# A change to a kernel

A Trainium2 kernel in Tile for eight cores. Each change is traced through the code before it is run; then its result is given, and at the end why.

## The inputs

From the reference program:

~~~python
kernel_name = 'mk_macaron_d1_jaxref_r8_a60bdd'
~~~

The reference program's inputs, by name, type and shape, before any split over the cores:

~~~text
L0_attn_x: bfloat16 [1, 2048, 128]
L0_attn_wq: bfloat16 [128, 128]
L0_attn_w_down: bfloat16 [128, 64]
L0_attn_wk_up: bfloat16 [64, 128]
L0_attn_wv_up: bfloat16 [64, 128]
L0_attn_wo: bfloat16 [128, 128]
L0_ffn_in_proj_w: bfloat16 [384, 128]
L0_ffn_in_proj_b: bfloat16 [384]
L0_ffn_out_proj_w: bfloat16 [128, 128]
L0_ffn_out_proj_b: bfloat16 [128]
L0_ffn_ln1_g: bfloat16 [128]
L0_ffn_ln1_b: bfloat16 [128]
L0_ffn_ln2_g: bfloat16 [128]
L0_ffn_ln2_b: bfloat16 [128]
L0_ffn_wg: bfloat16 [128, 8]
L0_ffn_w1: bfloat16 [8, 128, 512]
L0_ffn_b1: bfloat16 [8, 512]
L0_ffn_w2: bfloat16 [8, 512, 128]
L0_ffn_b2: bfloat16 [8, 128]
~~~

## The kernel

This version passes the check below. Lines that stand in the diff are not repeated here, as marked.

~~~python
import numpy as np
import ml_dtypes
import concourse.bass as bass
from concourse import mybir
from contextlib import ExitStack
BF = mybir.dt.bfloat16
F32 = mybir.dt.float32
U32 = mybir.dt.uint32
ALU = mybir.AluOpType
AF = mybir.ActivationFunctionType
ALL = [list(range(8))]
CORES = ("core_a", "core_b", "hbm")
SCALE = float(1.0 / np.sqrt(np.float32(8.0)))
def input_shard_spec():
    return {
        "L0_ffn_w1": (CORES, None, None),
        "L0_ffn_w2": (CORES, None, None),
        "L0_ffn_b1": (CORES, None),
        "L0_ffn_b2": (CORES, None),
    }
def _shared_table():
# ... lines 22 to 49 stand in the diff
    I = {k.replace("L0_ffn_", "").replace("L0_attn_", "a_"): v for k, v in ins.items()}
    out = outs[0]
    bf = ml_dtypes.bfloat16
    shared_d = nc.inline_tensor(_shared_table().astype(bf), name="shared_tab")
    core_d = nc.inline_tensor(_core_table().astype(bf), name="core_tab")
    with ExitStack() as es:
        wp = es.enter_context(tc.sbuf_pool(name="wp", bufs=1))
        sp = es.enter_context(tc.sbuf_pool(name="sp", bufs=2))
        pp = es.enter_context(tc.sbuf_pool(name="pp", bufs=6))
        psS = es.enter_context(tc.psum_pool(name="psS", bufs=3))
        psA = es.enter_context(tc.psum_pool(name="psA", bufs=1))
        psM = es.enter_context(tc.psum_pool(name="psM", bufs=1))
        def W(shape, dt=BF, name=None):
            return wp.tile(shape, dt, name=name)
        def M(dt=F32, wide=True):
            n = 512 if dt == F32 else 1024
# ... lines 66 to 113 stand in the diff
        mhalf = W([128, 1], F32, "mhalf")
        nc.vector.memset(mhalf[:], -0.5)
        ones = W([128, 128], BF, "ones")
        nc.vector.memset(ones[:], 1.0)
        onesH = W([128, 4, 32], BF, "onesH")
        nc.vector.memset(onesH[:], 0.0)
        for hh in range(4):
            nc.vector.memset(onesH[:, hh, 8 * hh : 8 * hh + 8], 1.0)
        ident32 = W([128, 128], F32, "ident32")
# ... lines 123 to 128 stand in the diff
        Kall = [W([128, 8, 128], BF, f"K{a}") for a in range(2)]
        Vall = [W([128, 8, 128], BF, f"V{a}") for a in range(2)]
        Fall = [W([64, 8, 2, 128], BF, f"F{a}") for a in range(2)]
        nc.vector.memset(b12all[:], 0.0)
        for f in range(2):
            for a in range(2):
                nc.vector.memset(Call[f][a][:], 0.0)
        shared_outs = [W12all, b12all, *Call[0], *Call[1], *Kall, *Vall, *Fall]
        cc = es.enter_context(
# ... lines 138 to 154 stand in the diff
        nc.vector.tensor_copy(owT[:], owT_p[:, 0:128])
        wf_p = M()
        nc.tensor.matmul(wf_p[:, 0:128], wv_s[:], owT[:], start=True, stop=True)
        G = W([128, 128], F32, "G")
        nc.vector.tensor_tensor(G[:], wf_p[:, 0:128], ident32[:], op=ALU.add)
        M1_p = M()
# ... lines 161 to 235 stand in the diff
                if shadow:
                    nc.vector.tensor_copy(o, i)
                else:
                    nc.scalar.copy(o, i)
            xT_p = m(BF if idn is ident else F32)
# ... lines 241 to 255 stand in the diff
            nT_p = m()
            nc.tensor.transpose(nT_p[:, 0:128], n1[:], ident32[:])
# ... lines 258 to 264 stand in the diff
            mx = sp.tile([128, 8], F32, name="mx")
# ... lines 266 to 277 stand in the diff
            y1 = sp.tile([128, 128], F32, name="y1")
            nc.gpsimd.tensor_tensor(y1[:], n1[:], g1b, op=ALU.mult)
# ... lines 280 to 292 stand in the diff
                nc.tensor.matmul(P[:, 0:512], yTb[:], W12all[:, 4 * h : 4 * h + 4, :].rearrange("p e k -> p (e k)"), start=True, stop=False)
                nc.tensor.matmul(P[:, 0:512], ones[:], b12all[:, 4 * h : 4 * h + 4, :].rearrange("p e k -> p (e k)"), start=False, stop=True)
                nc.vector.tensor_tensor(
                    pm[:, 4 * h : 4 * h + 4, :],
                    P[:, 0:512].rearrange("p (e k) -> p e k", e=4),
                    oh[:, 4 * h : 4 * h + 4].unsqueeze(2).to_broadcast([128, 4, 128]),
                    op=ALU.mult,
                )
                yield
            osel_p = m()
            for e in range(8):
                nc.tensor.matmul(osel_p[:, 0:128], ident, pm[:, e, :], start=e == 0, stop=e == 7)
            if shadow:
                osel = sp.tile([128, 128], F32, name="osel")
                nc.vector.tensor_copy(osel[:], osel_p[:, 0:128])
                osel = osel[:]
            else:
# ... lines 310 to 319 stand in the diff
            gk = sp.tile([128, 1], F32, name="gk")
            nc.vector.tensor_tensor(gk[:], keep[:], gate[:], op=ALU.mult)
# ... lines 322 to 328 stand in the diff
            yield
# ... lines 330 to 336 stand in the diff
            m3, r3 = stats(x1[a][:], "3", shadow)
            xn = sp.tile([128, 128], BF, name="xn")
            nc.vector.tensor_scalar(xn[:], x1[a][:], m3, r3, op0=ALU.subtract, op1=ALU.mult)
            xT_p = m(BF)
            nc.tensor.transpose(xT_p[:, 0:128], xn[:], ident)
            xnT = sp.tile([128, 128], BF, name="xnT")
            nc.vector.tensor_copy(xnT[:], xT_p[:, 0:128])
            yield
            qk_p = m()
            for w in range(4):
                nc.tensor.matmul(qk_p[:, w * 128 : w * 128 + 128], wqk[:, w, :], xnT[:], start=True, stop=True)
            cs_ = ct[:, a * 256 : a * 256 + 256]
            abk = sp.tile([128, 256], F32, name="abk")
            nc.vector.tensor_tensor(abk[:], qk_p[:, 0:256], cs_, op=ALU.mult)
            kx = sp.tile([128, 128], BF, name="kx")
            nc.vector.tensor_tensor(kx[:], abk[:, 0:128], abk[:, 128:256], op=ALU.add)
# ... lines 353 to 360 stand in the diff
            nc.tensor.matmul(v_p[:, 0:128], xnT[:], wvv[:], start=True, stop=True)
            v = sp.tile([128, 128], BF, name="v")
            if shadow:
                nc.vector.tensor_copy(v[:], v_p[:, 0:128])
# ... lines 365 to 383 stand in the diff
            blocks = [(b, j, h) for b in range(a + 1) for j in range(4) for h in range(2)]
            units = []
            two = []
            for blk in blocks:
# ... lines 388 to 429 stand in the diff
                    where[(blk, g)] = P[:, q // per, (q % per) * n : (q % per) * n + n]
            def pv(blk):
                b, j, h = blk
                j0 = j if b == a else 0
                for which in range(2):
# ... lines 435 to 441 stand in the diff
                                src,
                                start=not started and which == 0 and hh == 0,
                                stop=blk == blocks[-1] and which == 1 and hh == 3,
                                skip_group_check=True,
                            )
                started.append(blk)
            lag = 3
            for n in range(len(units) + lag):
                if n < len(units):
                    qk(units[n])
                if n >= lag:
                    for blk in units[n - lag][3]:
                        pv(blk)
                fill()
            R = sp.tile([128, 128], F32, name="R")
            nc.vector.reciprocal(R[:], acc[:, 1, :])
            On = sp.tile([128, 128], BF, name="On")
            nc.vector.tensor_tensor(
                On[:].rearrange("p (i j two) -> p j i two", j=4, two=2),
                acc[:, 0, :].rearrange("p (j i two) -> p j i two", j=4, two=2),
                R[:].rearrange("p (j i two) -> p j i two", j=4, two=2),
# ... lines 463 to 474 stand in the diff
        def chain(*gens):
            for g in gens:
                yield from g
        def zipped(g0, g1, lead):
            n = 0
            for _ in g0:
# ... lines 481 to 494 stand in the diff
~~~

## The check

Each version is built for the chip and then run in the instruction-level simulator with its race detector on. The run must end, and the outputs must be finite and agree with the reference within bounds. A version can fail by a data race, a semaphore race, a deadlock, NaN or inf, wrong values, a read of memory that it has not written, or a refusal by the build. The simulator fills memory that was never written with NaN and refuses most reads of bytes that still belong to an earlier tile. Tile gives a tile its slot at its first write; tiles of one tag take their slots in the order in which the code first writes them, while other ready work may be reordered; a deadlock over slots is found when the kernel is built.

## Change 1, to the kernel above

~~~diff
--- before.py
+++ after.py
@@ -22,28 +22,32 @@
     p = np.arange(128)
     ident = np.eye(128)
     center = np.eye(128) - 1.0 / 128
-    j = p // 2 % 4
-    before = ((j[:, None] == j[None]) & (p[:, None] < p[None])).astype(float)
-    page = (j[:, None] == np.arange(4)[None]).astype(float)
-    head = ((p[:, None] // 8) % 4 == np.arange(4)[None]).astype(float)
+    both = []
+    for j in (p % 4, p // 2 % 4):
+        both.append(((j[:, None] == j[None]) & (p[:, None] < p[None])).astype(float))
+        both.append((j[:, None] == np.arange(4)[None]).astype(float))
+    perm = np.zeros((128, 128))
+    perm[p, p // 8 * 8 + p % 4 * 2 + p // 4 % 2] = 1
+    head = (p[:, None] // 8 % 8 == np.arange(8)[None]).astype(float)
     iota = np.tile(np.arange(8.0), (128, 1))
-    return np.concatenate([ident, center, before, page, head, iota], 1).astype(np.float32)
+    return np.concatenate([ident, center, both[0], both[2], perm, both[1], both[3], head, iota], 1).astype(np.float32)
 def _core_table():
     p = np.arange(128)
     inv = 1.0 / 10000.0 ** (np.arange(0, 8, 2, dtype=np.float32) / 8)
     freq = inv[(p % 8) // 2]
-    out = np.zeros((8, 128, 768), np.float32)
+    out = np.zeros((8, 128, 896), np.float32)
     for c in range(8):
         for a in range(2):
-            tok = ((4 * a + p // 2 % 4) * 256 + 32 * c + p // 8 * 2 + p % 2).astype(np.float32)
+            tok = ((4 * a + p % 4) * 256 + 32 * c + p // 4).astype(np.float32)
             ang = (tok[None] * freq[:, None]).astype(np.float32)
             out[c, :, a * 256 : a * 256 + 128] = np.cos(ang)
             out[c, :, a * 256 + 128 : a * 256 + 256] = np.sin(ang)
         out[c, 0, 512:640] = np.where(p // 16 > c, -30000.0, 0.0)
-        jj = p // 2 % 4
-        for r in range(8):
-            for j in range(4):
-                out[c, r * 4 + j, 640:768] = (j < jj) | ((j == jj) & (r < c))
+        out[c, 64, 512:640] = out[c, 0, 512:640]
+        for f, jj in enumerate((p % 4, p // 2 % 4)):
+            for r in range(8):
+                for j in range(4):
+                    out[c, r * 4 + j, 640 + 128 * f : 768 + 128 * f] = (j < jj) | ((j == jj) & (r < c))
     return out
 def kernel(tc, ins, outs):
     nc = tc.nc
@@ -66,48 +70,48 @@
             if wide:
                 return psS.tile([128, 2 * n], dt, name="S", tag="S")
             return psM.tile([128, n], dt, name="m", tag="m")
+        sh = W([128, 664], BF, "sh")
+        nc.scalar.dma_start(out=sh[:], in_=shared_d[:, :])
+        ident, center, perm = sh[:, 0:128], sh[:, 128:256], sh[:, 512:640]
+        before = sh[:, 256:384], sh[:, 384:512]
+        page = sh[:, 640:644], sh[:, 644:648]
+        head, iota = sh[:, 648:656], sh[:, 656:664]
+        wv_s, ow_s = W([128, 128], BF, "wv_s"), W([128, 128], BF, "ow_s")
+        nc.scalar.dma_start(out=ow_s[:], in_=I["out_proj_w"][:, :])
+        nc.scalar.dma_start(out=wv_s[:], in_=I["in_proj_w"][256:384, :])
+        w1_s, w2_s = W([128, 512], BF, "w1_s"), W([128, 4, 128], BF, "w2_s")
+        nc.scalar.dma_start(out=w1_s[:], in_=I["w1"][0])
+        nc.scalar.dma_start(out=w2_s[:], in_=I["w2"][0].rearrange("(f p) k -> p f k", p=128))
         nc.scalar.preload_act_table_set("natural_log_exp_and_others")
-        sh = W([128, 400], BF, "sh")
-        nc.sync.dma_start(out=sh[:], in_=shared_d[:, :])
-        ident, center, before = sh[:, 0:128], sh[:, 128:256], sh[:, 256:384]
-        page, head, iota = sh[:, 384:388], sh[:, 388:392], sh[:, 392:400]
-        wv_s, ow_s = W([128, 128], BF, "wv_s"), W([128, 128], BF, "ow_s")
-        nc.sync.dma_start(out=ow_s[:], in_=I["out_proj_w"][:, :])
-        nc.sync.dma_start(out=wv_s[:], in_=I["in_proj_w"][256:384, :])
         pid = nc.sync.partition_id()
-        xv = I["a_x"][0].rearrange("(a j r i two) d -> r a two i j d", a=2, r=8, i=16, two=2)
+        xv = I["a_x"][0].rearrange("(a j r i) d -> r a i j d", a=2, r=8, i=32)
         x_in = []
         for a in range(2):
             t = W([128, 128], BF, f"x{a}")
-            for two in range(2):
-                half = t[:].rearrange("(n two) d -> two n d", two=2)[two]
-                nc.sync.dma_start(out=half, in_=xv[bass.ds(pid, 1), a, two])
+            nc.sync.dma_start(out=t[:], in_=xv[bass.ds(pid, 1), a])
             x_in.append(t)
-        ct = W([128, 768], BF, "ct")
+        ct = W([128, 896], BF, "ct")
         nc.sync.dma_start(out=ct[:], in_=core_d[bass.ds(pid, 1)].rearrange("o p f -> (o p) f"))
-        maskK, prior = ct[:, 512:640], ct[:, 640:768]
-        rows = W([128, 128], BF, "rows")
-        nc.gpsimd.memset(rows[:], 0.0)
-        nc.gpsimd.dma_start(out=rows[4:5, :], in_=I["in_proj_b"][256:384].unsqueeze(0))
-        nc.gpsimd.dma_start(out=rows[9:10, :], in_=I["out_proj_b"][:].unsqueeze(0))
-        nc.gpsimd.dma_start(out=rows[5:6, :], in_=I["ln1_g"][:].unsqueeze(0))
-        nc.gpsimd.dma_start(out=rows[6:7, :], in_=I["ln1_b"][:].unsqueeze(0))
-        nc.gpsimd.dma_start(out=rows[0:4, :], in_=I["b1"][0].rearrange("(f p) -> f p", p=128))
-        nc.gpsimd.dma_start(out=rows[7:8, :], in_=I["ln2_g"][:].unsqueeze(0))
-        nc.gpsimd.dma_start(out=rows[8:9, :], in_=I["ln2_b"][:].unsqueeze(0))
-        w1_s, w2_s = W([128, 512], BF, "w1_s"), W([128, 4, 128], BF, "w2_s")
-        nc.scalar.dma_start(out=w1_s[:], in_=I["w1"][0])
-        nc.scalar.dma_start(out=w2_s[:], in_=I["w2"][0].rearrange("(f p) k -> p f k", p=128))
+        maskK, prior = ct[:, 512:640], (ct[:, 640:768], ct[:, 768:896])
+        rowsA, rowsB = W([128, 128], BF, "rowsA"), W([128, 128], BF, "rowsB")
+        nc.vector.memset(rowsA[:], 0.0)
+        nc.vector.memset(rowsB[:], 0.0)
+        nc.gpsimd.dma_start(out=rowsA[0:1, :], in_=I["in_proj_b"][256:384].unsqueeze(0))
+        nc.gpsimd.dma_start(out=rowsA[1:2, :], in_=I["out_proj_b"][:].unsqueeze(0))
+        nc.gpsimd.dma_start(out=rowsA[2:3, :], in_=I["ln1_g"][:].unsqueeze(0))
+        nc.gpsimd.dma_start(out=rowsA[3:4, :], in_=I["ln1_b"][:].unsqueeze(0))
+        nc.gpsimd.dma_start(out=rowsB[0:4, :], in_=I["b1"][0].rearrange("(f p) -> f p", p=128))
+        nc.gpsimd.dma_start(out=rowsB[4:5, :], in_=I["b2"][:, :])
+        nc.gpsimd.dma_start(out=rowsB[5:6, :], in_=I["ln2_g"][:].unsqueeze(0))
+        nc.gpsimd.dma_start(out=rowsB[6:7, :], in_=I["ln2_b"][:].unsqueeze(0))
         wg_s = W([128, 8], BF, "wg_s")
-        nc.scalar.dma_start(out=wg_s[:], in_=I["wg"][:, :])
+        nc.sync.dma_start(out=wg_s[:], in_=I["wg"][:, :])
         wq_s, wd_s = W([128, 128], BF, "wq_s"), W([128, 64], BF, "wd_s")
         wkv_s, wo_s = W([64, 2, 128], BF, "wkv_s"), W([128, 128], BF, "wo_s")
-        nc.scalar.dma_start(out=wd_s[:], in_=I["a_w_down"][:, :])
-        nc.scalar.dma_start(out=wkv_s[:, 0, :], in_=I["a_wk_up"][:, :])
-        nc.scalar.dma_start(out=wkv_s[:, 1, :], in_=I["a_wv_up"][:, :])
+        nc.sync.dma_start(out=wd_s[:], in_=I["a_w_down"][:, :])
+        nc.sync.dma_start(out=wkv_s[:, 0, :], in_=I["a_wk_up"][:, :])
+        nc.sync.dma_start(out=wkv_s[:, 1, :], in_=I["a_wv_up"][:, :])
         nc.sync.dma_start(out=wq_s[:], in_=I["a_wq"][:, :])
-        b2row = W([1, 128], BF, "b2row")
-        nc.sync.dma_start(out=b2row[:], in_=I["b2"][:, :])
         nc.sync.dma_start(out=wo_s[:], in_=I["a_wo"][:, :])
         eps = W([128, 1], F32, "eps")
         nc.vector.memset(eps[:], 1e-5)
@@ -123,6 +127,9 @@
         nc.vector.tensor_copy(ident32[:], ident)
         center32 = W([128, 128], F32, "center32")
         nc.vector.tensor_copy(center32[:], center)
+        perm32 = W([128, 128], F32, "perm32")
+        iota32 = W([128, 8], U32, "iota32")
+        nc.vector.tensor_copy(iota32[:], iota)
         W12all = W([128, 8, 128], BF, "W12all")
         b12all = W([128, 8, 128], BF, "b12all")
         Call = [[W([128, 8], BF, f"C{f}{a}") for a in range(2)] for f in range(2)]
@@ -138,17 +145,16 @@
             tc.collective(replica_groups=ALL, shared_outs=[t[:] for t in shared_outs], sems=12)
         )
         sem_of = {id(t): cc.sems[n] for n, t in enumerate(shared_outs)}
-        def gather(dst, src, pattern, part=None, **kw):
+        def gather(dst, src, pattern, to=None, **kw):
             s = sem_of[id(dst)]
-            to = dst[:] if part is None else dst[0:part]
-            inc = cc.remote_dma_broadcast_einops(to, src, remote_sem=s, repeat=pattern, **kw)
+            inc = 0
+            for t, f in zip(to or [dst[:]], src if isinstance(src, list) else [src]):
+                inc += cc.remote_dma_broadcast_einops(t, f, remote_sem=s, repeat=pattern, **kw)
             cc.wait_inc(s, inc, acquire=[dst[:]])
-        Qf = [W([128, 4, 4, 128], BF, f"Qf{a}") for a in range(2)]
+        Qf = [W([128, 2, 4, 128], BF, f"Qf{a}") for a in range(2)]
         Vp = [W([128, 8, 4, 4, 32], BF, f"Vp{a}") for a in range(2)]
-        for a in range(2):
-            nc.gpsimd.memset(Qf[a][:], 0.0)
-        for a in range(2):
-            nc.gpsimd.memset(Vp[a][:], 0.0)
+        nc.vector.memset(Vp[0][:], 0.0)
+        nc.gpsimd.memset(Vp[1][:].rearrange("p x g h c -> p (x g h c)").bitcast(F32), 0.0)
         owT_p = M(BF)
         nc.tensor.transpose(owT_p[:, 0:128], ow_s[:], ident)
         owT = W([128, 128], BF, "owT")
@@ -161,75 +167,86 @@
         nc.tensor.matmul(M1_p[:, 0:128], center32[:], G[:], start=True, stop=True)
         M1 = W([128, 128], F32, "M1")
         nc.vector.tensor_copy(M1[:], M1_p[:, 0:128])
-        rows_p = M(BF)
-        nc.tensor.transpose(rows_p[:, 0:128], rows[:], ident)
-        cols = W([128, 10], F32, "cols")
-        nc.vector.tensor_copy(cols[:], rows_p[:, 0:10])
-        colsb = W([128, 10], BF, "colsb")
-        nc.vector.tensor_copy(colsb[:], rows_p[:, 0:10])
-        g1c, b1c = cols[:, 5:6], cols[:, 6:7]
+        rowsA_p = M(BF)
+        nc.tensor.transpose(rowsA_p[:, 0:128], rowsA[:], ident)
+        cols = W([128, 4], F32, "cols")
+        nc.vector.tensor_copy(cols[:], rowsA_p[:, 0:4])
+        bvb = W([128, 1], BF, "bvb")
+        nc.vector.tensor_copy(bvb[:], rowsA_p[:, 0:1])
+        g1c, b1c = cols[:, 2:3], cols[:, 3:4]
+        def row(rows, n):
+            return ident[:, n : n + 1].to_broadcast([128, 128]), rows[:]
         bias_p = M()
-        nc.tensor.matmul(bias_p[:, 0:128], colsb[:, 4:5].to_broadcast([128, 128]), owT[:], start=True, stop=False)
-        nc.tensor.matmul(bias_p[:, 0:128], ident[:, 9:10].to_broadcast([128, 128]), rows[:], start=False, stop=True)
+        nc.tensor.matmul(bias_p[:, 0:128], bvb[:].to_broadcast([128, 128]), owT[:], start=True, stop=False)
+        nc.tensor.matmul(bias_p[:, 0:128], *row(rowsA, 1), start=False, stop=True)
         biasbc = W([128, 128], F32, "biasbc")
         nc.scalar.copy(biasbc[:], bias_p[:, 0:128])
         wg32 = W([128, 8], F32, "wg32")
-        nc.gpsimd.tensor_copy(wg32[:], wg_s[:])
-        w1T_p = M(BF)
-        for f in range(4):
-            nc.tensor.transpose(w1T_p[:, f * 128 : f * 128 + 128], w1_s[:, f * 128 : f * 128 + 128], ident)
-        w1T = W([128, 512], BF, "w1T")
-        nc.scalar.copy(w1T[:], w1T_p[:, 0:512])
-        w12_p = M()
-        for f in range(4):
-            nc.tensor.matmul(w12_p[:, 0:128], w1T[:, f * 128 : f * 128 + 128], w2_s[:, f, :], start=f == 0, stop=f == 3)
-        w12 = W([128, 128], BF, "w12")
-        nc.scalar.copy(w12[:], w12_p[:, 0:128])
-        gather(W12all, w12[:], "R p f -> S p R f")
-        b12_p = M()
-        for f in range(4):
-            nc.tensor.matmul(b12_p[0:1, 0:128], colsb[:, f : f + 1], w2_s[:, f, :], start=f == 0, stop=f == 3)
-        b12 = W([1, 128], BF, "b12")
-        nc.vector.tensor_tensor(b12[:], b12_p[0:1, 0:128], b2row[:], op=ALU.add)
-        gather(b12all, b12[:], "R p f -> S p R f", part=1)
-        rep_p = M()
-        for n, src in enumerate((5, 6, 7, 8)):
-            nc.tensor.matmul(
-                rep_p[:, n * 128 : n * 128 + 128], ident[:, src : src + 1].to_broadcast([128, 128]), rows[:], start=True, stop=True
-            )
+        w12, b12 = W([128, 128], BF, "w12"), W([1, 128], BF, "b12")
         rep = W([128, 4, 128], F32, "rep")
-        nc.scalar.copy(rep[:, 0:2, :].rearrange("p a b -> p (a b)"), rep_p[:, 0:256])
-        nc.scalar.mul(rep[:, 2:4, :].rearrange("p a b -> p (a b)"), rep_p[:, 256:512], 0.5)
         g1b, b1b, g2h, b2h = (rep[:, n, :] for n in range(4))
         wqk = W([128, 4, 128], BF, "wqk")
-        wdT_p = M(BF)
-        nc.tensor.transpose(wdT_p[0:64, 0:128], wd_s[:], ident)
-        wdT = W([64, 128], BF, "wdT")
-        nc.scalar.copy(wdT[:], wdT_p[0:64, 0:128])
-        wkv_p = M()
-        nc.tensor.matmul(wkv_p[:, 0:256], wdT[:], wkv_s[:].rearrange("p a b -> p (a b)"), start=True, stop=True)
         wvv = W([128, 128], BF, "wvv")
-        nc.scalar.copy(wvv[:], wkv_p[:, 128:256])
-        nc.scalar.copy(wqk[:, 0, :], wkv_p[:, 0:128])
-        nc.gpsimd.tensor_copy(wqk[:, 2, :], wq_s[:])
-        for w in (0, 2):
-            pair = lambda n: wqk[:, n, :].rearrange("p (m two) -> p m two", two=2)
-            nc.gpsimd.tensor_scalar(pair(w + 1)[:, :, 0], pair(w)[:, :, 1], -1.0, None, op0=ALU.mult)
-            nc.gpsimd.tensor_copy(pair(w + 1)[:, :, 1], pair(w)[:, :, 0])
-        def stats(src, nm, shadow):
+        def setup():
+            w1T_p = M(BF)
+            for f in range(4):
+                nc.tensor.transpose(w1T_p[:, f * 128 : f * 128 + 128], w1_s[:, f * 128 : f * 128 + 128], ident)
+            w1T = W([128, 512], BF, "w1T")
+            nc.scalar.copy(w1T[:], w1T_p[:, 0:512])
+            yield
+            w12_p = M()
+            for f in range(4):
+                nc.tensor.matmul(w12_p[:, 0:128], w1T[:, f * 128 : f * 128 + 128], w2_s[:, f, :], start=f == 0, stop=f == 3)
+            nc.scalar.copy(w12[:], w12_p[:, 0:128])
+            gather(W12all, w12[:], "R p f -> S p R f")
+            nc.vector.tensor_copy(wg32[:], wg_s[:])
+            yield
+            colB_p = M(BF)
+            nc.tensor.transpose(colB_p[:, 0:128], rowsB[:], ident)
+            colsb = W([128, 4], BF, "colsb")
+            nc.scalar.copy(colsb[:], colB_p[:, 0:4])
+            b12_p = M()
+            for f in range(4):
+                nc.tensor.matmul(b12_p[0:1, 0:128], colsb[:, f : f + 1], w2_s[:, f, :], start=f == 0, stop=False)
+            nc.tensor.matmul(b12_p[0:1, 0:128], ident[:, 4:5], rowsB[:], start=False, stop=True)
+            nc.scalar.copy(b12[:], b12_p[0:1, 0:128])
+            gather(b12all, b12[:], "R p f -> S p R f", to=[b12all[0:1]])
+            yield
+            rep_p = M()
+            for n, src in enumerate((row(rowsA, 2), row(rowsA, 3), row(rowsB, 5), row(rowsB, 6))):
+                nc.tensor.matmul(rep_p[:, n * 128 : n * 128 + 128], *src, start=True, stop=True)
+            nc.scalar.copy(rep[:, 0:2, :].rearrange("p a b -> p (a b)"), rep_p[:, 0:256])
+            nc.scalar.mul(rep[:, 2:4, :].rearrange("p a b -> p (a b)"), rep_p[:, 256:512], 0.5)
+            yield
+            wdT_p = M(BF)
+            nc.tensor.transpose(wdT_p[0:64, 0:128], wd_s[:], ident)
+            wdT = W([64, 128], BF, "wdT")
+            nc.scalar.copy(wdT[:], wdT_p[0:64, 0:128])
+            wkv_p = M()
+            nc.tensor.matmul(wkv_p[:, 0:256], wdT[:], wkv_s[:].rearrange("p a b -> p (a b)"), start=True, stop=True)
+            nc.scalar.copy(wvv[:], wkv_p[:, 128:256])
+            nc.scalar.copy(wqk[:, 0, :], wkv_p[:, 0:128])
+            nc.scalar.copy(wqk[:, 2, :], wq_s[:])
+            yield
+            for w in (0, 2):
+                pair = lambda n: wqk[:, n, :].rearrange("p (m two) -> p m two", two=2)
+                nc.scalar.mul(pair(w + 1)[:, :, 0], pair(w)[:, :, 1], -1.0)
+                nc.scalar.copy(pair(w + 1)[:, :, 1], pair(w)[:, :, 0])
+            yield
+        def stats(src, nm, pool):
             s6 = sp.tile([128, 6], F32, name="s6")
             nc.vector.bn_stats(s6[:], src)
             mv = sp.tile([128, 2], F32, name="mv" + nm)
             nc.vector.bn_aggr(mv[:], s6[:])
             r = sp.tile([128, 1], F32, name="r" + nm)
-            if shadow:
+            if pool:
                 nc.gpsimd.tensor_tensor(r[:], mv[:, 1:2], eps[:], op=ALU.add)
                 nc.gpsimd.tensor_tensor(r[:], r[:], mhalf[:], op=ALU.pow)
             else:
                 nc.scalar.activation(r[:], mv[:, 1:2], AF.Ln, bias=eps[:])
                 nc.scalar.activation(r[:], r[:], AF.Exp, scale=-0.5)
             return mv[:, 0:1], r[:]
-        def ffn(f, a, xin, idn, dst, shadow):
+        def ffn(f, a, xin, idn, dst, shadow, pool):
             def m(dt=F32):
                 return M(dt, wide=not shadow)
             def copy(o, i):
@@ -241,15 +258,13 @@
             nc.tensor.transpose(xT_p[:, 0:128], xin, idn)
             xT = sp.tile([128, 128], F32, name="xT")
             copy(xT[:], xT_p[:, 0:128])
-            _, r0 = stats(xin, "0", shadow)
-            xb = sp.tile([128, 128], F32, name="xb")
-            nc.gpsimd.tensor_tensor(xb[:], xin, b2h, op=ALU.add)
+            _, r0 = stats(xin, "0", pool in (1, 3))
             yield
             z = m()
             nc.tensor.matmul(z[:, 0:128], xT[:], M1[:], start=True, stop=True)
             u = sp.tile([128, 128], F32, name="u")
             nc.vector.scalar_tensor_tensor(u[:], z[:, 0:128], r0, biasbc[:], op0=ALU.mult, op1=ALU.add)
-            m1, r1 = stats(u[:], "1", shadow)
+            m1, r1 = stats(u[:], "1", pool in (1, 3))
             n1 = sp.tile([128, 128], F32, name="n1")
             nc.vector.tensor_scalar(n1[:], u[:], m1, r1, op0=ALU.subtract, op1=ALU.mult)
             yield
@@ -258,7 +273,7 @@
             yT = sp.tile([128, 128], F32, name="yT")
             nc.vector.tensor_scalar(yT[:], nT_p[:, 0:128], g1c, b1c, op0=ALU.mult, op1=ALU.add)
             yTb = sp.tile([128, 128], BF, name="yTb")
-            nc.gpsimd.tensor_copy(yTb[:], yT[:])
+            (nc.vector.tensor_copy if pool in (1, 3) else nc.scalar.copy)(yTb[:], yT[:])
             yield
             lg = m()
             nc.tensor.matmul(lg[:, 0:8], yT[:], wg32[:], start=True, stop=True)
@@ -266,12 +281,10 @@
             nc.vector.max(mx[:], lg[:, 0:8])
             ix = sp.tile([128, 8], U32, name="ix")
             nc.vector.max_index(ix[:], mx[:], lg[:, 0:8])
-            ixf = sp.tile([128, 1], F32, name="ixf")
-            nc.vector.tensor_copy(ixf[:], ix[:, 0:1])
             oh = sp.tile([128, 8], BF, name="oh")
-            nc.vector.tensor_scalar(oh[:], iota, ixf[:], None, op0=ALU.is_equal)
+            nc.vector.tensor_tensor(oh[:], iota32[:], ix[:, 0:1].to_broadcast([128, 8]), op=ALU.is_equal)
             nmx = sp.tile([128, 1], F32, name="nmx")
-            nc.gpsimd.tensor_scalar(nmx[:], mx[:, 0:1], -1.0, None, op0=ALU.mult)
+            nc.vector.tensor_scalar(nmx[:], mx[:, 0:1], -1.0, None, op0=ALU.mult)
             ex = sp.tile([128, 8], F32, name="ex")
             es_ = sp.tile([128, 1], F32, name="es_")
             nc.scalar.activation(ex[:], lg[:, 0:8], AF.Exp, bias=nmx[:], accum_out=es_[:])
@@ -280,13 +293,15 @@
             nc.gpsimd.tensor_tensor(y1[:], y1[:], b1b, op=ALU.add)
             yield
             cnt = m()
-            nc.tensor.matmul(cnt[0:4, 0:8], page, oh[:], start=True, stop=True)
+            nc.tensor.matmul(cnt[0:4, 0:8], page[f], oh[:], start=True, stop=True)
             cs = sp.tile([4, 8], BF, name="cs")
             nc.vector.tensor_copy(cs[:], cnt[0:4, 0:8])
-            gather(Call[f][a], cs[:], "R p f -> S (R p) f", part=32)
+            gather(Call[f][a], cs[:], "R p f -> S (R p) f", to=[Call[f][a][0:32]])
             gate = sp.tile([128, 1], F32, name="gate")
             nc.vector.reciprocal(gate[:], es_[:])
             yield
+            xb = sp.tile([128, 128], F32, name="xb")
+            nc.gpsimd.tensor_tensor(xb[:], xin, b2h, op=ALU.add)
             pm = sp.tile([128, 8, 128], BF, name="pm")
             for h in range(2):
                 P = m()
@@ -310,10 +325,10 @@
                 osel = osel_p[:, 0:128]
             yield
             loc = m()
-            nc.tensor.matmul(loc[:, 0:8], before, oh[:], start=True, stop=False)
+            nc.tensor.matmul(loc[:, 0:8], before[f], oh[:], start=True, stop=False)
             if a == 1:
                 nc.tensor.matmul(loc[:, 0:8], ones[:], Call[f][0][:], start=False, stop=False)
-            nc.tensor.matmul(loc[:, 0:8], prior, Call[f][a][:], start=False, stop=True)
+            nc.tensor.matmul(loc[:, 0:8], prior[f], Call[f][a][:], start=False, stop=True)
             kj = sp.tile([128, 8], F32, name="kj")
             keep = sp.tile([128, 1], F32, name="keep")
             nc.vector.scalar_tensor_tensor(kj[:], loc[:, 0:8], 256.0, oh[:], op0=ALU.is_lt, op1=ALU.mult, accum_out=keep[:])
@@ -322,7 +337,7 @@
             u2 = sp.tile([128, 128], F32, name="u2")
             nc.vector.scalar_tensor_tensor(u2[:], osel, gk[:], y1[:], op0=ALU.mult, op1=ALU.add)
             yield
-            m2, r2 = stats(u2[:], "2", shadow)
+            m2, r2 = stats(u2[:], "2", pool >= 2)
             t = sp.tile([128, 128], F32, name="t")
             nc.vector.scalar_tensor_tensor(t[:], u2[:], m2, g2h, op0=ALU.subtract, op1=ALU.mult)
             nc.vector.scalar_tensor_tensor(dst, t[:], r2, xb[:], op0=ALU.mult, op1=ALU.add)
@@ -330,7 +345,6 @@
         x1 = [W([128, 128], F32, f"x1{a}") for a in range(2)]
         x2 = [W([128, 128], F32, f"x2{a}") for a in range(2)]
         y3 = [W([128, 128], BF, f"y3{a}") for a in range(2)]
-        headb = head
         def qkv(a, shadow):
             def m(dt=F32):
                 return M(dt, wide=not shadow)
@@ -353,8 +367,8 @@
             gather(Kall[a], kx[:], "R p t -> S p R t")
             abq = sp.tile([128, 256], F32, name="abq")
             nc.vector.tensor_tensor(abq[:], qk_p[:, 256:512], cs_, op=ALU.mult)
-            qx = sp.tile([128, 4, 16, 2], BF, name="qx")
-            perm = lambda ap: ap.rearrange("p (i j two) -> p j i two", j=4, two=2)
+            qx = sp.tile([128, 4, 32], BF, name="qx")
+            perm = lambda ap: ap.rearrange("p (i j) -> p j i", j=4)
             nc.vector.tensor_tensor(qx[:], perm(abq[:, 0:128]), perm(abq[:, 128:256]), op=ALU.add)
             yield
             v_p = m()
@@ -365,19 +379,18 @@
             else:
                 nc.scalar.copy(v[:], v_p[:, 0:128])
             gather(Vall[a], v[:], "R (i jh) f -> S (R i) jh f", sizes={"jh": 8, "i": 16})
-            for g in range(4):
-                rs = slice(32 * g, 32 * g + 32)
+            for gl in range(2):
                 nc.vector.tensor_tensor(
-                    Qf[a][rs, g, :, :],
-                    qx[rs].rearrange("p j i two -> p (j i two)").unsqueeze(1).to_broadcast([32, 4, 128]),
-                    headb[rs].unsqueeze(2).to_broadcast([32, 4, 128]),
+                    Qf[a][:, gl, :, :],
+                    qx[:].rearrange("p j i -> p (j i)").unsqueeze(1).to_broadcast([128, 4, 128]),
+                    head[:, 4 * gl : 4 * gl + 4].unsqueeze(2).to_broadcast([128, 4, 128]),
                     op=ALU.mult,
                 )
             yield
             flat = Vp[a][:].rearrange("p x g h c -> p (x g) (h c)")
             vsrc = Vall[a][:].rearrange("p x (g c) -> p (x g) c", g=4)
             for hh in range(4):
-                nc.gpsimd.tensor_copy(flat[:, :, 40 * hh : 40 * hh + 8], vsrc[:, :, 8 * hh : 8 * hh + 8])
+                nc.vector.tensor_copy(flat[:, :, 40 * hh : 40 * hh + 8], vsrc[:, :, 8 * hh : 8 * hh + 8])
             yield
         def attend(a, fill):
             acc = psA.tile([128, 2, 128], F32, name="acc")
@@ -388,42 +401,48 @@
                 b, j, h = blk
                 nj = 4 - j if b == a else 4
                 if nj >= 3:
-                    units.append(([(blk, 0), (blk, 1)], nj * 128, 1, []))
-                    units.append(([(blk, 2), (blk, 3)], nj * 128, 1, [blk]))
+                    units.append(([(blk, 0), (blk, 2)], nj * 128, 1, []))
+                    units.append(([(blk, 1), (blk, 3)], nj * 128, 1, [blk]))
                 elif nj == 2:
-                    units.append(([(blk, g) for g in range(4)], 256, 2, [blk]))
+                    units.append(([(blk, g) for g in (0, 1, 2, 3)], 256, 2, [blk]))
                 else:
                     two.append(blk)
                     if len(two) == 2:
-                        units.append(([(bk, g) for bk in two for g in range(4)], 128, 4, list(two)))
+                        units.append(([(bk, g) for g in range(4) for bk in two], 128, 4, list(two)))
             where = {}
             started = []
             def qk(unit):
                 pieces, n, per, _ = unit
                 S = psS.tile([128, 2, 512], F32, name="S", tag="S")
-                for q, (blk, g) in enumerate(pieces):
-                    b, j, h = blk
-                    j0 = j if b == a else 0
-                    diag = b == a
-                    lhsT = Kall[b][:].rearrange("p r (i x) -> p (r i) x", x=8)[:, :, 2 * j + h]
-                    dst = S[:, q // per, (q % per) * n : (q % per) * n + n]
-                    nc.tensor.matmul(
-                        dst,
-                        lhsT,
-                        Qf[a][:, g, :, 32 * j0 : 128],
-                        start=True,
-                        stop=not diag,
-                        skip_group_check=True,
-                    )
-                    if diag:
-                        nc.tensor.matmul(
-                            dst.rearrange("p (h c) -> p h c", h=4)[:, :, 0:32],
-                            maskK,
-                            ones[:].rearrange("p (h c) -> p h c", h=4),
-                            start=False,
-                            stop=True,
-                            skip_group_check=True,
-                        )
+                half = len(pieces) // 2
+                for step in range(2):
+                    for q0 in range(half):
+                        for q in (q0, q0 + half):
+                            blk, g = pieces[q]
+                            b, j, h = blk
+                            diag = b == a
+                            if step and not diag:
+                                continue
+                            rows = slice(0, 64) if g < 2 else slice(64, 128)
+                            dst = S[:, q // per, (q % per) * n : (q % per) * n + n]
+                            if step == 0:
+                                nc.tensor.matmul(
+                                    dst,
+                                    Kall[b][rows].rearrange("p r (i x) -> p (r i) x", x=8)[:, :, 4 * h + j],
+                                    Qf[a][rows, g % 2, :, 32 * (j if diag else 0) : 128],
+                                    start=q % per == 0,
+                                    stop=not diag,
+                                    skip_group_check=True,
+                                )
+                            else:
+                                nc.tensor.matmul(
+                                    dst.rearrange("p (h c) -> p h c", h=4)[:, :, 0:32],
+                                    maskK[rows],
+                                    ones[rows].rearrange("p (h c) -> p h c", h=4),
+                                    start=False,
+                                    stop=True,
+                                    skip_group_check=True,
+                                )
                 P = pp.tile([128, 2, 512], BF, name="P")
                 nc.scalar.activation(P[:, :, 0 : per * n], S[:, :, 0 : per * n], AF.Exp, scale=SCALE)
                 for q, (blk, g) in enumerate(pieces):
@@ -435,7 +454,7 @@
                     for hh in range(4):
                         for g in range(4):
                             src = where[(blk, g)].rearrange("p (h c) -> p h c", h=4)[:, hh, :]
-                            lhsT = Vp[b][:, 2 * j + h, g, hh, :] if which == 0 else onesH[:, hh, :]
+                            lhsT = Vp[b][:, 4 * h + j, g, hh, :] if which == 0 else onesH[:, hh, :]
                             nc.tensor.matmul(
                                 acc[32 * g : 32 * g + 32, which, 32 * j0 : 128],
                                 lhsT,
@@ -463,12 +482,14 @@
                 op=ALU.mult,
             )
             at_p = M(wide=False)
-            nc.tensor.matmul(at_p[:, 0:128], On[:], wo_s[:], start=True, stop=True)
-            nc.vector.tensor_tensor(x2[a][:], x1[a][:], at_p[:, 0:128], op=ALU.add)
+            nc.tensor.matmul(at_p[:, 0:128], perm32[:], x1[a][:], start=True, stop=False)
+            nc.tensor.matmul(at_p[:, 0:128], On[:], wo_s[:], start=False, stop=True)
+            nc.vector.tensor_copy(x2[a][:], at_p[:, 0:128])
         def finish(a):
             gather(Fall[a], y3[a][:], "R (ij two) f -> S ij R two f", sizes={"two": 2})
             ov = out[0].rearrange("(a j r i two) d -> a i j r (two d)", a=2, r=8, i=16, two=2)
             nc.sync.dma_start(out=ov[a], in_=Fall[a][:].rearrange("p r two d -> p r (two d)"))
+        nc.vector.tensor_copy(perm32[:], perm)
         def run(gen):
             for _ in gen:
                 pass
@@ -481,14 +502,22 @@
                 n += 1
                 if n > lead:
                     next(g1, None)
-        first = chain(ffn(0, 0, x_in[0][:], ident, x1[0][:], False), qkv(0, False))
-        second = chain(ffn(0, 1, x_in[1][:], ident, x1[1][:], True), qkv(1, True))
-        zipped(first, second, 2)
+        first = chain(ffn(0, 0, x_in[0][:], ident, x1[0][:], False, 0), qkv(0, False))
+        second = chain(ffn(0, 1, x_in[1][:], ident, x1[1][:], True, 2), qkv(1, True))
+        prep = setup()
+        next(first)
+        next(prep)
+        next(prep)
+        next(first)
+        next(prep)
+        next(prep)
+        second = chain(prep, second)
+        zipped(first, second, 0)
         attend(0, lambda: next(second, None))
         run(second)
-        third = chain(ffn(1, 0, x2[0][:], ident32[:], y3[0][:], True))
+        third = ffn(1, 0, x2[0][:], ident32[:], y3[0][:], True, 3)
         attend(1, lambda: next(third, None))
         run(third)
         finish(0)
-        run(ffn(1, 1, x2[1][:], ident32[:], y3[1][:], False))
+        run(ffn(1, 1, x2[1][:], ident32[:], y3[1][:], False, 0))
         finish(1)
~~~

### Trace

1. The diff in order.
   - `_shared_table`: two `before`/`page` pairs, a `perm`, an 8-column `head`; `sh` grows from 400 to 664 columns.
   - `_core_table`: new token order, mask also on row 64, two priors; `ct` becomes 896 wide.
   - Loads: `x` by one DMA per `a`; `rows` split into `rowsA` and `rowsB`; several queues swapped.
   - New `perm32`, `iota32`. `gather` takes `to=`. `Qf` shrinks to `[128,2,4,128]` and loses its memset; `Vp` memsets move.
   - Weight preparation becomes the generator `setup()`, in S-tag PSUM tiles.
   - `ffn` and `stats` get `pool`; `oh` is a U32 compare; `xb` moves later.
   - `qkv`, `qk`, `pv`: blocks indexed `4 * h + j`; contraction over 64 rows; new start flags.
   - `attend`: residual added through `perm32` in PSUM.
   - The driver interleaves `first`, `prep` and `second`.

2. Table columns. The concat is ident 0:128, center 128:256, both[0] 256:384, both[2] 384:512, perm 512:640, both[1] 640:644, both[3] 644:648, head 648:656, iota 656:664. The loop appends before, page, before, page, so both[0] and both[2] are the befores. All slices of `sh` match. `prior` is `ct[:, 640:768]` and `768:896`, as written with `640 + 128 * f`.

3. Token order. `"(a j r i) d -> r a i j d"` puts token (4a+j)*256+32r+i at partition p = 4i+j. The core table uses j = p % 4 and i = p // 4: p=0 gives j 0, i 0; p=5 gives j 1, i 1; p=127 gives j 3, i 31. Within one j, growing p is growing i, so `p[:, None] < p[None]` still means "earlier in the page". FFN f=0 takes page[0], before[0], prior[0]. Closed.

4. Does the second FFN see the old order? perm sends p to `p // 8 * 8 + p % 4 * 2 + p // 4 % 2`. p=5: 0+2+1=3; old position 3 has j = 3//2%4 = 1, two = 1, i = 0, which is token offset 1, the same as p=5. p=127: 120+6+1=127. matmul forms `perm32.T @ x1`, so row 3 receives x1[5]. `On` is arranged `(i j two)`, and `qx` is `"p (i j) -> p j i"` with i = 2*i16+two, so acc columns (j, i16, two) agree. `finish` still writes the old order, and f=1 uses the `p // 2 % 4` tables. Closed.

5. Key and value blocks. p = i16*8 + 4*two + j, so `x=8` index is `4 * h + j` with h = two, as both `qk` and `pv` have it. `Vall` with `jh` 8 has the same index.

6. Head mask. Row p belongs to head p//8; `p // 8 % 8` numbers it inside a 64-row half. `Qf[a][:, gl]` uses head columns 4gl..4gl+3. For g=3: rows 64:128, g%2=1, columns 4..7, rows 96..127. Rows 64..95 of that slice are zeroed by the multiplication. Is `Qf` wholly written without its memset? gl = 0, 1 each write `[128,4,128]`, the whole tile; no NaN is left.

7. Diagonal mask. `maskK[rows]` is 64 rows; row 0 or row 64 holds the -30000 pattern, by `out[c, 64, 512:640] = out[c, 0, 512:640]`. Other rows of that range are zero, so the sum against `ones[rows]` equals one mask row in either half.

8. Start flags. The Trainium skill's PSUM page says the first_mm flag clears the bits of the whole bank in the written quadrants. Does one piece destroy another?
   - per=1: q=0 in bank 0, q=1 in bank 1, each starts.
   - per=2: order q 0,2,1,3; starts at 0 (bank 0) and 2 (bank 1); 1 and 3 find clear bits and overwrite.
   - per=4: order 0,4,1,5,2,6,3,7; starts at 0 and 4 only.
   - The masks run in step 1, after all starts, and add on set bits. Closed by `start=q % per == 0`.

9. Row tiles. The same page says different row tiles writing one bank at once raise a collision. per=1: g 0 or 1 in bank 0, g 2 or 3 in bank 1. per=2: g 0,1 bank 0; 2,3 bank 1. per=4: `for g in range(4) for bk in two` gives q 0..3 = g 0,0,1,1 and q 4..7 = g 2,2,3,3. Thus the low half always writes bank 0 and the high half bank 1, the masks included. A slot is reused only after the Exp has read it. Closed.

10. Unit shapes. nj=3: rhs is 4 × (128−32) = 384 columns, matching n=384 in one bank. A block's last unit (1,3) carries `[blk]`, after (0,2), so `where` is full by `pv`. At lag 3, five P tiles are live against six.

11. Rows. `rowsA` 0..3 are the V part of in_proj_b, out_proj_b, ln1_g, ln1_b; `cols` 2 and 3 are g1c, b1c. `rowsB` 0..3 are b1, 4 b2, 5 and 6 ln2. `row(rowsB, 5)` selects row 5 by the ident column. b12 adds row 4 through `ident[:, 4:5]`, one output partition, K 128. The four `rep_p` starts share a bank, but none accumulates. The memsets precede the DMAs on the same tiles, which Tile orders.

12. Setup order. `setup` yields six times. Trips: first 1, prep 1, prep 2, first 2, prep 3, prep 4; then `zipped` with lead 0: first 3, prep 5, first 4, prep 6, first 5, then `second`. Reads: `wg32` in first 4, written in prep 2; `rep` in first 4 (`g1b`), written in prep 4; `xb` now reads `b2h` still later; `W12all` and `b12all` gathered in prep 2 and 3; `wqk` and `wvv`, from prep 5 and 6, are needed only in `qkv`. No read precedes its write.

13. Slots. PSUM: S 3×2 banks, acc 1, m 1, eight in all, unchanged. prep tiles are consumed inside their stage. `osel_p` is held across a yield by `first`, but prep is finished by then and `second` uses tag m. At `at_p` a suspended shadow generator holds no m tile, since it copies `osel` first. In `sp`, two interleaved FFNs take one tile each per name against two slots. No cycle appears.

14. Operands. `at_p` mixes an fp32 matmul and a bf16 one in one group; both end as fp32 adds in PSUM, and the Trainium skill does not say that the types must agree. `perm32` is filled before the generators run. The local `perm` lambda in `qkv` shadows only there. `oh` compares U32 values 0..7, exact in the vector engine's fp32. GpSimd operands (`xb`, `y1`, pooled `r`, the bitcast memset of 4096 bf16 as 2048 fp32) are all SBUF.

15. `gather` sums the returned increments into the one wait for `s`; each destination keeps its own semaphore and is gathered once. `b12all[0:1]` and `Call[f][a][0:32]` repeat the old `dst[0:part]`, the rest being zeroed before the collective. The body of the einops call is unseen, yet its result already served as a count for `wait_inc`.

16. Weighing. No fault was followed to a failure. The riskiest new access is the pair of half-array matmuls into S; it is closed by the piece order, which keeps each row half in its own bank, and by `start=q % per == 0`. A smaller remaining risk is a builder check on the mixed group or the U32 compare. The forecast is a pass.

Verdict before the run: it passes the check (chance of passing: 82 in 100).

### Result

The version passed the check.

## Why change 1 passed

A near version read memory that it had not written, or went out of bounds:

~~~text
concourse.bass_interp.WorkerFailure: Worker process crashed during simulation: 1 (exit code 1), 2 (exit code 1), 3 (exit code 1), 4 (exit code 1), 5 (exit code 1), 6 (exit code 1), 7 (exit code 1), 8 (exit code 1)
Worker 1 raised RuntimeError: Attempt to read data for sbuf tensor rep_225 (id: 54) accessed memory that's uninitialized
(The other workers' errors are in this exception's `raised`, and on stderr.)
~~~

From that version to this one:

~~~diff
--- before.py
+++ after.py
@@ -260,6 +260,4 @@
             copy(xT[:], xT_p[:, 0:128])
             _, r0 = stats(xin, "0", pool in (1, 3))
-            xb = sp.tile([128, 128], F32, name="xb")
-            nc.gpsimd.tensor_tensor(xb[:], xin, b2h, op=ALU.add)
             yield
             z = m()
@@ -303,4 +301,6 @@
             nc.vector.reciprocal(gate[:], es_[:])
             yield
+            xb = sp.tile([128, 128], F32, name="xb")
+            nc.gpsimd.tensor_tensor(xb[:], xin, b2h, op=ALU.add)
             pm = sp.tile([128, 8, 128], BF, name="pm")
             for h in range(2):
~~~

The place most easily broken is where `setup()` turned straight-line weight preparation into a generator, so that `rep` gets its bytes only when the fourth `next(prep)` runs: `nc.scalar.copy(rep[:, 0:2, :]...)` and `nc.scalar.mul(rep[:, 2:4, :]..., 0.5)`. Tile takes dependencies from the order in which the running code issues accesses, so a read issued before those lines run has no producer to wait for.

The driver runs `next(first)` once before any `prep` stage. In the near version that first stage of `ffn` held `nc.gpsimd.tensor_tensor(xb[:], xin, b2h, op=ALU.add)`, and `b2h` is `rep[:, 3, :]`. The message names the tile: `rep_225` "accessed memory that's uninitialized". The only differing lines are the two that make `xb`.

Here they stand after the `yield` that follows the `gate` reciprocal, so they run in the sixth stage of the FFN. By then `first` has passed the two early calls, prep 3 and prep 4 have run, and `rep` is whole. `second = chain(prep, second)` likewise puts all of `setup` before the second FFN. The rule comes from the message and the check's statement: a read of never-written memory can fail the check.

On a chip. No chip run of this version is shown, and a pass in the simulator leaves that open.

The trace in hindsight. Step 12 decided it: it orders the stages and notes that `xb` "now reads `b2h` still later", after prep 4 writes `rep`. It did not say that the old place would have failed, in the first `next(first)`.

Step 12's "`rep` in first 4 (`g1b`)" and "`wg32` in first 4" are right. Step 13's "`osel_p` is held across a yield by `first`, but prep is finished by then" holds because `first` reaches `osel_p` at its eighth call, after prep 6. Step 10's "five P tiles are live" follows from `lag = 3` and from a block's pieces lying in two successive units.

Inexact: step 13's "one tile each per name". `stats` takes a new `s6` at each call, three times in one FFN; it does no harm, because `bn_aggr` reads each `s6` within the same call.

The result settles the doubts of steps 14 and 16 for the builder: mixed group and U32 compare. Step 15 rested on the unseen body of the einops call.

To carry over. When straight-line preparation becomes a generator interleaved with its consumers, list for each tile it fills the stage that writes it and the first stage that reads it, through aliases such as `b2h`, and compare them in the driver's order of `next` calls.
